# A change to a kernel

A Trainium2 kernel in Tile for eight cores. Each change is traced through the code before it is run; then its result is given, and at the end why.

## The reference

~~~python
import numpy as np
import jax
import jax.numpy as jnp
def _softmax(x, axis=-1):
    return jax.nn.softmax(x, axis=axis)
def _gelu(x):
    return jax.nn.gelu(x, approximate=True)
def _silu(x):
    return jax.nn.silu(x)
def _sigmoid(x):
    return jax.nn.sigmoid(x)
def _layernorm(x, axis=-1, eps=1e-05):
    m = jnp.mean(x, axis=axis, keepdims=True)
    v = jnp.var(x, axis=axis, keepdims=True)
    return (x - m) / jnp.sqrt(v + eps)
def _scatter_add(tgt, idx, src, axis=0):
    return tgt.at[idx].add(src)
def _segment_sum(src, seg, n):
    return jax.ops.segment_sum(src, seg, n)
kernel_name = 'mk_prb_d1_jaxref_r4_5a2ba7'
def setup_float32(seed: int=0):
    np.random.seed(seed)
    _w = jnp.asarray
    def _L0_attn_setup():
        import jax, jax.numpy as jnp
        import numpy as np
        DIM = 512
        N_HEADS = 16
        KV_RANK = 128
        NOPE = 128
        ROPE = 64
        VDIM = 128
        QK_HEAD = NOPE + ROPE
        THETA = 10000.0
        EPS = 1e-06
        SCALE = QK_HEAD ** (-0.5)
        NEG_INF = -1e+30
        def precompute_freqs(seq_len, head_dim, theta=THETA):
            freqs = 1.0 / theta ** (np.arange(0, head_dim, 2, dtype=np.float32) / head_dim)
            ang = np.outer(np.arange(seq_len, dtype=np.float32), freqs)
            return (jnp.asarray(np.cos(ang)), jnp.asarray(np.sin(ang)))
        def apply_rope(x, cos, sin):
            x2 = x.reshape(*x.shape[:-1], -1, 2)
            x0, x1 = (x2[..., 0], x2[..., 1])
            c = cos[None, :, None, :]
            s = sin[None, :, None, :]
            r0 = x0 * c - x1 * s
            r1 = x0 * s + x1 * c
            return jnp.stack([r0, r1], axis=-1).reshape(x.shape)
        def rmsnorm(x, w, eps=EPS):
            rms = jnp.sqrt(jnp.mean(x * x, axis=-1, keepdims=True) + eps)
            return x / rms * w
        key = jax.random.key(0)
        ks = jax.random.split(key, 5)
        B, S = (2, 512)
        sc = lambda n: 1.0 / np.sqrt(n)
        return {'x': jax.random.normal(ks[0], (B, S, DIM), jnp.float32), 'wq': jax.random.normal(ks[1], (N_HEADS * QK_HEAD, DIM), jnp.float32) * sc(DIM), 'wkv_a': jax.random.normal(ks[2], (KV_RANK + ROPE, DIM), jnp.float32) * sc(DIM), 'wkv_b': jax.random.normal(ks[3], (N_HEADS * (NOPE + VDIM), KV_RANK), jnp.float32) * sc(KV_RANK), 'wo': jax.random.normal(ks[4], (DIM, N_HEADS * VDIM), jnp.float32) * sc(N_HEADS * VDIM), 'kv_norm_w': jnp.ones((KV_RANK,), jnp.float32)}
    _L0_attn_in = _L0_attn_setup()
    def _L0_ffn_setup():
        import jax, jax.numpy as jnp
        import numpy as np
        B, S, D_IN, D_OUT = (4, 512, 512, 512)
        EPS = 1e-10
        key = jax.random.key(0)
        kx, kw, kb = jax.random.split(key, 3)
        x = jax.random.normal(kx, (B, S, D_IN), dtype=jnp.float32)
        weight = jax.random.normal(kw, (D_OUT, D_IN), dtype=jnp.float32) * 0.02
        bias = jax.random.normal(kb, (D_OUT,), dtype=jnp.float32) * 0.02
        return {'x': x, 'weight': weight, 'bias': bias}
    _L0_ffn_in = _L0_ffn_setup()
    _d = {'L0_attn_x': _L0_attn_in['x'], 'L0_attn_wq': _L0_attn_in['wq'], 'L0_attn_wkv_a': _L0_attn_in['wkv_a'], 'L0_attn_wkv_b': _L0_attn_in['wkv_b'], 'L0_attn_wo': _L0_attn_in['wo'], 'L0_attn_kv_norm_w': _L0_attn_in['kv_norm_w'], 'L0_ffn_weight': _L0_ffn_in['weight'], 'L0_ffn_bias': _L0_ffn_in['bias']}
    _x0 = _d['L0_attn_x']
    _d['L0_attn_x'] = jax.random.normal(jax.random.fold_in(jax.random.key(0), 1), (1, 2048, 512), dtype=_x0.dtype)
    del _x0
    return _d
def reference_float32(L0_attn_x, L0_attn_wq, L0_attn_wkv_a, L0_attn_wkv_b, L0_attn_wo, L0_attn_kv_norm_w, L0_ffn_weight, L0_ffn_bias):
    def _L0_attn_ref(x, wq, wkv_a, wkv_b, wo, kv_norm_w):
        import jax, jax.numpy as jnp
        import numpy as np
        DIM = 512
        N_HEADS = 16
        KV_RANK = 128
        NOPE = 128
        ROPE = 64
        VDIM = 128
        QK_HEAD = NOPE + ROPE
        THETA = 10000.0
        EPS = 1e-06
        SCALE = QK_HEAD ** (-0.5)
        NEG_INF = -1e+30
        def precompute_freqs(seq_len, head_dim, theta=THETA):
            freqs = 1.0 / theta ** (np.arange(0, head_dim, 2, dtype=np.float32) / head_dim)
            ang = np.outer(np.arange(seq_len, dtype=np.float32), freqs)
            return (jnp.asarray(np.cos(ang)), jnp.asarray(np.sin(ang)))
        def apply_rope(x, cos, sin):
            x2 = x.reshape(*x.shape[:-1], -1, 2)
            x0, x1 = (x2[..., 0], x2[..., 1])
            c = cos[None, :, None, :]
            s = sin[None, :, None, :]
            r0 = x0 * c - x1 * s
            r1 = x0 * s + x1 * c
            return jnp.stack([r0, r1], axis=-1).reshape(x.shape)
        def rmsnorm(x, w, eps=EPS):
            rms = jnp.sqrt(jnp.mean(x * x, axis=-1, keepdims=True) + eps)
            return x / rms * w
        B, S, _ = x.shape
        cos, sin = precompute_freqs(S, ROPE)
        q = (x @ wq.T).reshape(B, S, N_HEADS, QK_HEAD)
        q_nope, q_pe = (q[..., :NOPE], q[..., NOPE:])
        q_pe = apply_rope(q_pe, cos, sin)
        kv = x @ wkv_a.T
        kv_lat, k_pe = (kv[..., :KV_RANK], kv[..., KV_RANK:])
        k_pe = apply_rope(k_pe[:, :, None, :], cos, sin)[:, :, 0, :]
        wkv_b_h = wkv_b.reshape(N_HEADS, NOPE + VDIM, KV_RANK)
        q_lat = jnp.einsum('bshd,hdc->bshc', q_nope, wkv_b_h[:, :NOPE])
        kv_cache = rmsnorm(kv_lat, kv_norm_w)
        scores = (jnp.einsum('bshc,btc->bsht', q_lat, kv_cache) + jnp.einsum('bshr,btr->bsht', q_pe, k_pe)) * SCALE
        causal = jnp.tril(jnp.ones((S, S), bool))
        scores = jnp.where(causal[None, :, None, :], scores, NEG_INF)
        attn = jax.nn.softmax(scores, axis=-1)
        out_lat = jnp.einsum('bsht,btc->bshc', attn, kv_cache)
        out = jnp.einsum('bshc,hdc->bshd', out_lat, wkv_b_h[:, NOPE:])
        return out.reshape(B, S, N_HEADS * VDIM) @ wo.T
    def _L0_ffn_ref(x, weight, bias):
        import jax, jax.numpy as jnp
        import numpy as np
        B, S, D_IN, D_OUT = (4, 512, 512, 512)
        EPS = 1e-10
        scale = jnp.mean(jnp.abs(weight))
        w_t = jnp.clip(jnp.round(weight / (scale + EPS)), -1.0, 1.0)
        w_ste = weight + jax.lax.stop_gradient(w_t * scale - weight)
        return jnp.einsum('bsi,oi->bso', x, w_ste) + bias
    x = L0_attn_x
    xn = _layernorm(x, axis=-1)
    x = x + _L0_attn_ref(xn, L0_attn_wq, L0_attn_wkv_a, L0_attn_wkv_b, L0_attn_wo, L0_attn_kv_norm_w) + _L0_ffn_ref(xn, L0_ffn_weight, L0_ffn_bias)
    return x
_drawn_inputs = setup_float32
def setup_float32(seed=0):
    import zlib
    import numpy as np
    out = dict(_drawn_inputs(seed))
    spreads = {'L0_attn_kv_norm_w': (1.0, 0.2)}
    factors = {'L0_ffn_bias': 3.017}
    for name, (base, spread) in spreads.items():
        noise = np.random.default_rng([zlib.crc32(name.encode()), seed]).standard_normal(out[name].shape)
        drawn = base * np.exp(spread * noise) if base else spread * noise
        out[name] = jnp.asarray(drawn.astype(out[name].dtype))
    for name, factor in factors.items():
        out[name] = (out[name] * factor).astype(out[name].dtype)
    return out
def setup_inputs():
    return {k: jnp.asarray(v).astype(jnp.bfloat16) for k, v in setup_float32(0).items()}
def reference(**inputs):
    out = reference_float32(**{k: v.astype(jnp.float32) for k, v in inputs.items()})
    return jax.tree.map(lambda v: v.astype(jnp.bfloat16), out)
~~~

## The kernel

This version passes the check below. Lines that stand in the diff are not repeated here, as marked.

~~~python
import numpy as np
import concourse.bass as bass
from concourse import mybir
BF = mybir.dt.bfloat16
F32 = mybir.dt.float32
ALU = mybir.AluOpType
ACTF = mybir.ActivationFunctionType
AX = mybir.AxisListType
ET = mybir.EngineType
S, D, H = 2048, 512, 16
NOPE, ROPE, KV = 128, 64, 128
QKH = NOPE + ROPE
SCALE = float(QKH ** -0.5)
GROUPS = [list(range(8))]
def input_shard_spec():
    ax = ("core_a", "core_b", "hbm")
    return {"L0_attn_wo": (None, ax), "L0_attn_wq": (ax, None), "L0_attn_wkv_b": (ax, None)}
def _tables():
    bf = mybir.dt.np(BF)
    freqs = 1.0 / 10000.0 ** (np.arange(0, ROPE, 2, dtype=np.float32) / ROPE)
    ang = np.outer(np.arange(S, dtype=np.float32), freqs).astype(np.float32)
    cos, sin = np.cos(ang), np.sin(ang)
    c2 = np.repeat(cos, 2, axis=1)
    s2 = np.repeat(sin, 2, axis=1)
    s2[:, 0::2] *= -1.0
    cr = c2.reshape(256, 8, 64)
    sr = s2.reshape(256, 8, 64)
    qt = np.zeros((8, 128, 2, 256), np.float32)
    kt = np.zeros((8, 128, 2, 2, 64), np.float32)
    for r in range(8):
        for u in range(2):
            qt[r, 64 * u:64 * u + 64, 0] = cr[:, r].T
            qt[r, 64 * u:64 * u + 64, 1] = sr[:, r].T
        kt[r, :, 0] = cr[:, r].reshape(2, 128, 64).transpose(1, 0, 2)
        kt[r, :, 1] = sr[:, r].reshape(2, 128, 64).transpose(1, 0, 2)
    mask = np.zeros((8, 128, 16), np.float32)
    for r in range(8):
        for rr in range(8):
            for i in range(16):
                for ii in range(16):
                    mask[r, rr * 16 + i, ii] = 1.0 if (8 * i + rr) <= (8 * ii + r) else 0.0
    ident = np.eye(128, dtype=np.float32)
    perm = np.zeros((128, 128), np.float32)
    for p in range(128):
        perm[p, p ^ 1] = 1.0
    cst = np.concatenate([ident, perm], axis=1)
    pos = (8 * np.arange(128).reshape(8, 1, 16) + np.arange(8).reshape(1, 8, 1)).reshape(1024).astype(np.float32)
    own = (8 * np.arange(128).reshape(1, 128, 1) + np.arange(8).reshape(8, 1, 1)).astype(np.float32)
    return qt.astype(bf), kt, mask.astype(bf), cst.astype(bf), pos, own
def kernel(tc, ins, outs):
    with tc.manual_schedule():
        _kernel(tc, ins, outs)
def _kernel(tc, ins, outs):
    nc = tc.nc
    x, wq = ins["L0_attn_x"], ins["L0_attn_wq"]
    wkva, wkvb, wo = ins["L0_attn_wkv_a"], ins["L0_attn_wkv_b"], ins["L0_attn_wo"]
    kvw, fw, fb = ins["L0_attn_kv_norm_w"], ins["L0_ffn_weight"], ins["L0_ffn_bias"]
    out = outs[0]
    qt_np, kt_np, mask_np, cst_np, pos_np, own_np = _tables()
    qt_d = nc.inline_tensor(qt_np, name="qtab")
    kt_d = nc.inline_tensor(kt_np, name="ktab")
    mask_d = nc.inline_tensor(mask_np, name="masktab")
    cst_d = nc.inline_tensor(cst_np, name="csttab")
    pos_d = nc.inline_tensor(pos_np, name="postab")
    own_d = nc.inline_tensor(own_np, name="owntab")
    with tc.sbuf_pool(name="sb", bufs=1) as sb, tc.psum_pool(name="ps", bufs=1) as pp:
        def T(shape, dt, name, bufs=1):
            return sb.tile(shape, dt, name=name, tag=name, bufs=bufs)
        def PS(tag, shape, dt=F32):
            return pp.tile(shape, dt, name="ps_" + tag, tag=tag, bufs=2 if tag == "sc" else 1)
        cst = T([128, 256], BF, "cst")
        ident, perm = cst[:, 0:128], cst[:, 128:256]
        wbo = T([128, 2, 2, 128], BF, "wbo")
        wqn = T([128, 2, 512], BF, "wqn")
        wqp = T([128, 512], BF, "wqp")
        wa = T([128, 2, 512], BF, "wa")
        x_sb = T([128, 2, 512], BF, "x_sb")
        kt = T([128, 2, 2, 64], F32, "kt")
        qt = T([128, 2, 256], BF, "qt")
        mask = T([128, 16], BF, "mask")
        kvw_b = T([128, 128], BF, "kvw_b")
        wo_sb = T([128, 4, 256], BF, "wo_sb")
        fw_sb = T([128, 4, 512], BF, "fw_sb")
        fb_b = T([128, 512], BF, "fb_b")
        wqv = wq[:, :].rearrange("(h e) i -> e h i", e=QKH)
        nc.scalar.dma_start(out=wbo[:], in_=wkvb[:, :].rearrange("(h two d) k -> d h two k", h=2, two=2))
        nc.scalar.dma_start(out=wqn[:], in_=wqv[0:128])
        nc.scalar.dma_start(out=cst[:], in_=cst_d[:, :])
        pid = nc.sync.partition_id()
        xv = x[0].rearrange("(b p r) d -> r p b d", b=2, r=8)
        nc.sync.dma_start(out=x_sb[:], in_=xv[bass.ds(pid, 1)][0])
        nc.gpsimd.dma_start(out=wqp[0:64], in_=wqv[128:192, 0])
        nc.gpsimd.dma_start(out=wqp[64:128], in_=wqv[128:192, 1])
        nc.gpsimd.dma_start(out=wa[:, 0], in_=wkva[0:128, :])
# ... lines 95 to 105 stand in the diff
        nc.vector.memset(ones[:], 1.0)
        nc.vector.memset(onesf[:], 1.0)
        nc.vector.memset(mhalf[:], -0.5)
        wp = [T([128, 8, 512], BF, "wp%d" % u) for u in range(2)]
        wqpT = T([128, 8, 512], BF, "wqpT")
        kall = T([128, 8, 512], BF, "kall")
        wov = T([128, 8, 1024], BF, "wov")
        ccm = tc.collective(replica_groups=GROUPS, shared_outs=[wp[0][:], wp[1][:], wqpT[:], kall[:], wov[:]], sems=5)
        cc = ccm.__enter__()
        def bcast(k, dst, src):
# ... lines 116 to 127 stand in the diff
            nc.tensor.transpose(pt[:, 128 * k:128 * k + 128], wqp[:, 128 * k:128 * k + 128], ident)
        nc.scalar.copy(wqpm[:], pt[:])
        w_wp0 = bcast(0, wp[0], wpm[0])
        w_wp1 = bcast(1, wp[1], wpm[1])
        w_pe = bcast(2, wqpT, wqpm)
        waT = T([128, 4, 192], BF, "waT")
        pt = PS("y", [128, 4, 256], BF)
        for k in range(4):
            nc.tensor.transpose(pt[:, k, 0:128], wa[:, 0, 128 * k:128 * k + 128], ident)
            nc.tensor.transpose(pt[:, k, 128:192], wa[0:64, 1, 128 * k:128 * k + 128], ident[0:64, 0:64])
        nc.scalar.copy(waT[:], pt[:, :, 0:192])
        st = T([128, 2, 6], F32, "st")
        mv = T([128, 2, 2], F32, "mv")
        rstd = T([128, 2], F32, "rstd")
        xn = T([128, 2, 512], BF, "xn")
        xnT = T([128, 4, 256], BF, "xnT")
        for b in range(2):
            nc.vector.bn_stats(out=st[:, b], in_=x_sb[:, b])
        for b in range(2):
            nc.vector.bn_aggr(out=mv[:, b], in_=st[:, b])
        nc.vector.tensor_single_scalar(rstd[:], mv[:, :, 1], 1e-5, ALU.add)
# ... lines 149 to 160 stand in the diff
                nc.tensor.transpose(pt[:, k], xn[:, b, 128 * k:128 * k + 128], ident)
            if b == 0:
                nc.vector.tensor_copy(xnT[:, :, 0:128], pt[:])
            else:
                nc.scalar.copy(xnT[:, :, 128:256], pt[:])
        kvp = PS("av", [128, 2, 512])
        for b in range(2):
            for k in range(4):
                nc.tensor.matmul(kvp[:, b, 0:192], xnT[:, k, 128 * b:128 * b + 128], waT[:, k], start=k == 0, stop=k == 3)
        ss = T([128, 2], F32, "ss")
        junk = T([128, 2048], F32, "junk")
        rr = T([128, 2], F32, "rr")
        kvn = T([128, 2, 128], BF, "kvn")
        kr1 = T([128, 2, 64], F32, "kr1")
        kr2 = T([128, 2, 64], F32, "kr2")
# ... lines 176 to 215 stand in the diff
                for k in range(4):
# ... lines 217 to 240 stand in the diff
                p = 4 * c2 + jj
# ... lines 242 to 292 stand in the diff
                madd = T([128, 16], F32, "madd")
                nc.sync.dma_start(out=thr[:], in_=own_d[:, :, :][bass.ds(pid, 1)][0])
# ... lines 295 to 303 stand in the diff
                for q in range(8):
                    u, p = q // 4, 4 * un["g"] + q % 4
                    hs = slice(64 * u, 64 * u + 64)
                    for c in range(nch):
                        ps = PS("l", [128, 512])
                        nc.tensor.matmul(ps[:], qT[:, 8 * u + p, a:a + 128], kT[:, 0, 4 * c:4 * c + 4].rearrange("c j r i -> c (j r i)"), start=True, stop=False)
                        nc.tensor.matmul(ps[:], qpe[hs, p, a:a + 128], kT[hs, 1, 4 * c:4 * c + 4].rearrange("c j r i -> c (j r i)"), start=False, stop=True)
                        d = c - (nch - 2)
                        if d >= 0:
                            nc.vector.tensor_tensor(ps[:], ps[:], pos[:, 512 * d:512 * d + 512], ALU.add)
                        nc.vector.tensor_reduce(mx[:, q, c:c + 1], ps[:], AX.X, ALU.max)
                m = T([128, 8], F32, "m", bufs=2)
                nc.vector.tensor_reduce(m[:], mx[:, :, 0:nch], AX.X, ALU.max)
# ... lines 317 to 400 stand in the diff
                bad = T([128, 1], F32, "bad")
                lf = lall[:].rearrange("p a b -> p (a b)")
                nc.vector.tensor_single_scalar(ok[:], lf, LOW, ALU.is_ge)
                nc.vector.tensor_single_scalar(ok2[:], lf, HIGH, ALU.is_le)
# ... lines 405 to 410 stand in the diff
                fa = T([128, 8, 8], F32, "fa")
                nc.vector.tensor_copy(fm[:], fp[:, 0:1].to_broadcast([128, 8]))
                with tc.collective(replica_groups=GROUPS, shared_outs=[fa[:]], sems=1) as c2:
                    (rs,) = c2.sems
                    inc = c2.remote_dma_broadcast_einops(fa[:], fm[:], remote_sem=rs, repeat="R p f -> S p R f")
                    c2.wait_inc(rs, inc, acquire=[fa[:]])
# ... lines 417 to 456 stand in the diff
            nc.vector.memset(fr[:], 1.0)
        flag = nc.values_load(fr[0:1, 0:1].bitcast(mybir.dt.int32))
        with tc.If(flag != 0):
            attend(True)
~~~

## The check

Each version is built for the chip and then run in the instruction-level simulator with its race detector on. The run must end, and the outputs must be finite and agree with the reference within bounds. A version can fail by a data race, a semaphore race, a deadlock, NaN or inf, wrong values, a read of memory that it has not written, or a refusal by the build. The simulator fills memory that was never written with NaN and refuses most reads of bytes that still belong to an earlier tile. Tile gives a tile its slot at its first write; tiles of one tag take their slots in the order in which the code first writes them, while other ready work may be reordered; a deadlock over slots is found when the kernel is built.

## Change 1, to the kernel above

~~~diff
--- before.py
+++ after.py
@@ -95,11 +95,6 @@
         nc.gpsimd.dma_start(out=wa[0:64, 1], in_=wkva[128:192, :])
         nc.sync.dma_start(out=kt[:], in_=kt_d[:, :, :, :, :][bass.ds(pid, 1)][0])
         nc.sync.dma_start(out=kvw_b[:], in_=kvw[:].unsqueeze(0).to_broadcast([128, 128]))
-        nc.sync.dma_start(out=fw_sb[:], in_=fw[:, :].rearrange("(b p) i -> p b i", p=128))
-        nc.sync.dma_start(out=wo_sb[:], in_=wo[:, :].rearrange("(b p) e -> p b e", p=128))
-        nc.sync.dma_start(out=qt[:], in_=qt_d[:, :, :, :][bass.ds(pid, 1)][0])
-        nc.sync.dma_start(out=mask[:], in_=mask_d[:, :, :][bass.ds(pid, 1)][0])
-        nc.sync.dma_start(out=fb_b[:], in_=fb[:].unsqueeze(0).to_broadcast([128, 512]))
         ones = T([128, 128], BF, "ones")
         onesf = T([128, 128], F32, "onesf")
         mhalf = T([128, 2], F32, "mhalf")
@@ -116,12 +111,11 @@
             inc = cc.remote_dma_broadcast_einops(dst[:], src[:], remote_sem=cc.sems[k], repeat="R p f -> S p R f")
             return lambda: cc.wait_inc(cc.sems[k], inc, acquire=[dst[:]])
         wpm = [T([128, 512], BF, "wpm%d" % u) for u in range(2)]
-        pw = PS("sc", [128, 2, 4, 128])
         for u in range(2):
+            pw = PS("sc", [128, 4, 128])
             for k in range(4):
-                nc.tensor.matmul(pw[:, u, k], wqn[:, u, 128 * k:128 * k + 128], wbo[:, u, 0], start=True, stop=True)
-        nc.vector.tensor_copy(wpm[0][:], pw[:, 0].rearrange("p k c -> p (k c)"))
-        nc.scalar.copy(wpm[1][:], pw[:, 1].rearrange("p k c -> p (k c)"))
+                nc.tensor.matmul(pw[:, k], wqn[:, u, 128 * k:128 * k + 128], wbo[:, u, 0], start=True, stop=True)
+            (nc.scalar.copy if u == 0 else nc.vector.tensor_copy)(wpm[u][:], pw[:].rearrange("p k c -> p (k c)"))
         wqpm = T([128, 512], BF, "wqpm")
         pt = PS("l", [128, 512], BF)
         for k in range(4):
@@ -149,12 +143,6 @@
         nc.gpsimd.tensor_tensor(rstd[:], rstd[:], mhalf[:], ALU.pow)
         for b in range(2):
             nc.vector.tensor_scalar(xn[:, b], x_sb[:, b], mv[:, b, 0:1], rstd[:, b:b + 1], ALU.subtract, ALU.mult)
-        woT = T([128, 2, 512], BF, "woT")
-        pt = PS("l", [128, 2, 512], BF)
-        for hh in range(2):
-            for b in range(4):
-                nc.tensor.transpose(pt[:, hh, 128 * b:128 * b + 128], wo_sb[:, b, 128 * hh:128 * hh + 128], ident)
-        nc.scalar.copy(woT[:], pt[:])
         for b in range(2):
             pt = PS("sc", [128, 4, 128], BF)
             for k in range(4):
@@ -176,40 +164,20 @@
         kpe = T([128, 2, 2, 64], BF, "kpe")
         for b in range(2):
             nc.scalar.activation(junk[:, 0:128], kvp[:, b, 0:128], ACTF.Square, accum_out=ss[:, b:b + 1])
-        nc.vector.tensor_scalar(rr[:], ss[:], 1.0 / 128.0, 1e-6, ALU.mult, ALU.add)
-        nc.gpsimd.tensor_tensor(rr[:], rr[:], mhalf[:], ALU.pow)
         kp = kvp[:, :, 128:192]
         kp2 = kp.rearrange("p b (k two) -> p b k two", two=2)
         kr2v = kr2[:].rearrange("p b (k two) -> p b k two", two=2)
         sv = kt[:, 1].rearrange("p b (k two) -> p b k two", two=2)
         nc.vector.tensor_tensor(kr1[:], kp, kt[:, 0], ALU.mult)
+        nc.vector.tensor_scalar(rr[:], ss[:], 1.0 / 128.0, 1e-6, ALU.mult, ALU.add)
+        nc.gpsimd.tensor_tensor(rr[:], rr[:], mhalf[:], ALU.pow)
         nc.vector.tensor_tensor(kr2v[:, :, :, 0], kp2[:, :, :, 1], sv[:, :, :, 0], ALU.mult)
         nc.vector.tensor_tensor(kr2v[:, :, :, 1], kp2[:, :, :, 0], sv[:, :, :, 1], ALU.mult)
         nc.vector.tensor_tensor(kpe[:], kr1[:].unsqueeze(2).to_broadcast([128, 2, 2, 64]), kr2[:].unsqueeze(2).to_broadcast([128, 2, 2, 64]), ALU.add)
         for b in range(2):
             nc.vector.scalar_tensor_tensor(kvn[:, b], kvp[:, b, 0:128], rr[:, b:b + 1], kvw_b[:], ALU.mult, ALU.mult)
-        pv = PS("sc", [128, 2, 512])
-        for hh in range(2):
-            nc.tensor.matmul(pv[:, hh], wbo[:, hh, 1], woT[:, hh], start=True, stop=True)
-        wvm = T([128, 1024], BF, "wvm")
-        nc.scalar.copy(wvm[:], pv[:].rearrange("p h o -> p (h o)"))
-        kmine = T([128, 512], BF, "kmine")
-        pt = PS("l", [128, 4, 128], BF)
-        for b in range(2):
-            nc.tensor.transpose(pt[:, 2 + b], kpe[:, b].rearrange("p u e -> p (u e)"), ident)
-        for b in range(2):
-            nc.tensor.transpose(pt[:, b], kvn[:, b], ident)
-        nc.vector.tensor_copy(kmine[:], pt[:].rearrange("p a t -> p (a t)"))
-        w_k = bcast(3, kall, kmine)
-        w_ov = bcast(4, wov, wvm)
-        w_wp0()
-        w_wp1()
-        w_pe()
-        w_k()
-        w_ov()
-        ccm.__exit__(None, None, None)
         qT = T([128, 16, 256], BF, "qT")
-        for c4 in range(4):
+        def qchunk(c4):
             pq = PS("sc", [128, 4, 256])
             for jj in range(4):
                 u, p = divmod(4 * c4 + jj, 8)
@@ -217,24 +185,38 @@
                     nc.tensor.matmul(pq[:, jj], wp[u][:, p, 128 * k:128 * k + 128], xnT[:, k], start=k == 0, stop=k == 3)
             nc.vector.tensor_copy(qT[:, 4 * c4:4 * c4 + 2], pq[:, 0:2])
             nc.scalar.copy(qT[:, 4 * c4 + 2:4 * c4 + 4], pq[:, 2:4])
-        fwf = fw_sb[:].rearrange("p b i -> p (b i)")
-        ab = T([128, 1], F32, "ab")
-        nc.scalar.activation(junk[:], fwf, ACTF.Abs, accum_out=ab[:])
-        pb = PS("y", [128, 512])
-        nc.tensor.matmul(pb[:, 0:1], onesf[:], ab[:], start=True, stop=True)
-        scl = T([128, 3], F32, "scl")
-        nc.vector.tensor_single_scalar(scl[:, 0:1], pb[:, 0:1], 1.0 / (512 * 512), ALU.mult)
-        nc.vector.tensor_scalar(scl[:, 1:2], scl[:, 0:1], 1e-10, 0.5, ALU.add, ALU.mult)
-        nc.vector.tensor_single_scalar(scl[:, 2:3], scl[:, 1:2], -1.0, ALU.mult)
-        wneg = T([128, 2048], BF, "wneg")
-        wt = T([128, 2048], BF, "wt")
-        nc.vector.tensor_scalar(wneg[:], fwf, scl[:, 2:3], None, ALU.is_lt)
-        nc.vector.tensor_scalar(wt[:], fwf, scl[:, 1:2], None, ALU.is_gt)
-        nc.vector.tensor_tensor(wt[:], wt[:], wneg[:], ALU.subtract)
+        w_wp0()
+        qchunk(0)
+        kmine = T([128, 512], BF, "kmine")
+        pt = PS("l", [128, 4, 128], BF)
+        for b in range(2):
+            nc.tensor.transpose(pt[:, 2 + b], kpe[:, b].rearrange("p u e -> p (u e)"), ident)
+        for b in range(2):
+            nc.tensor.transpose(pt[:, b], kvn[:, b], ident)
+        nc.vector.tensor_copy(kmine[:], pt[:].rearrange("p a t -> p (a t)"))
+        w_k = bcast(3, kall, kmine)
+        w_wp1()
+        w_pe()
+        w_k()
+        nc.gpsimd.dma_start(out=wo_sb[:], in_=wo[:, :].rearrange("(b p) e -> p b e", p=128))
+        nc.gpsimd.dma_start(out=fw_sb[:], in_=fw[:, :].rearrange("(b p) i -> p b i", p=128))
+        nc.gpsimd.dma_start(out=fb_b[:], in_=fb[:].unsqueeze(0).to_broadcast([128, 512]))
+        nc.sync.dma_start(out=qt[:], in_=qt_d[:, :, :, :][bass.ds(pid, 1)][0])
+        nc.sync.dma_start(out=mask[:], in_=mask_d[:, :, :][bass.ds(pid, 1)][0])
+        qchunk(1)
+        qchunk(2)
+        qchunk(3)
+        kT = T([128, 2, 16, 8, 16], BF, "kT")
+        for a in range(2):
+            for hj in range(2):
+                src = kall[:, :, 256 * a + 128 * hj:256 * a + 128 * hj + 128].rearrange("c r (j i) -> c j r i", i=16)
+                nc.vector.tensor_copy(kT[:, a, 8 * hj:8 * hj + 8], src)
+        def kblk(a, j):
+            return kT[:, a, j].rearrange("c r i -> c (r i)")
         qr = T([128, 8, 256], BF, "qr")
         qa = T([128, 8, 256], BF, "qa")
         qpe = T([128, 8, 256], BF, "qpe")
-        for c2 in range(2):
+        def qpe_proj(c2):
             pq = PS("sc", [128, 4, 256])
             sl = slice(4 * c2, 4 * c2 + 4)
             for jj in range(4):
@@ -242,51 +224,83 @@
                 for k in range(4):
                     nc.tensor.matmul(pq[:, jj], wqpT[:, p, 128 * k:128 * k + 128], xnT[:, k], start=k == 0, stop=k == 3)
             nc.scalar.copy(qr[:, sl], pq[:])
+            nc.vector.tensor_tensor(qa[:, sl], qr[:, sl], qt[:, 0:1].to_broadcast([128, 4, 256]), ALU.mult)
+        def qpe_rot(c2):
+            for hf in range(2):
+                sl = slice(4 * c2 + 2 * hf, 4 * c2 + 2 * hf + 2)
+                pq2 = PS("l" if hf == 0 else "y", [128, 2, 256])
+                nc.tensor.matmul(pq2[:], perm, qr[:, sl], start=True, stop=True)
+                nc.vector.tensor_tensor(qpe[:, sl], pq2[:], qt[:, 1:2].to_broadcast([128, 2, 256]), ALU.mult)
+                nc.vector.tensor_tensor(qpe[:, sl], qpe[:, sl], qa[:, sl], ALU.add)
+        qpe_proj(0)
+        qpe_proj(1)
+        kvt = T([128, 16, 128], BF, "kvt")
+        pt = PS("sc", [128, 16, 128], BF)
+        qpe_rot(0)
+        for j in range(16):
+            nc.tensor.transpose(pt[:, j], kblk(0, j), ident)
+        nc.scalar.copy(kvt[:], pt[:])
+        woT = T([128, 2, 512], BF, "woT")
+        wvm = T([128, 1024], BF, "wvm")
+        ab = T([128, 1], F32, "ab")
+        scl = T([128, 3], F32, "scl")
+        wneg = T([128, 2048], BF, "wneg")
+        wt = T([128, 2048], BF, "wt")
         wtT = T([128, 4, 512], BF, "wtT")
-        for k in range(4):
-            pt = PS("l" if k % 2 == 0 else "y", [128, 512], BF)
+        xb = T([128, 2, 512], F32, "xb")
+        fwf = fw_sb[:].rearrange("p b i -> p (b i)")
+        def fill_woT():
+            pt = PS("av", [128, 2, 512], BF)
+            for hh in range(2):
+                for b in range(4):
+                    nc.tensor.transpose(pt[:, hh, 128 * b:128 * b + 128], wo_sb[:, b, 128 * hh:128 * hh + 128], ident)
+            nc.vector.tensor_copy(woT[:], pt[:])
+        def fill_wov():
+            pv = PS("av", [128, 2, 512])
+            for hh in range(2):
+                nc.tensor.matmul(pv[:, hh], wbo[:, hh, 1], woT[:, hh], start=True, stop=True)
+            nc.vector.tensor_copy(wvm[:], pv[:].rearrange("p h o -> p (h o)"))
+            bcast(4, wov, wvm)()
+            ccm.__exit__(None, None, None)
+            for b in range(2):
+                nc.gpsimd.tensor_tensor(xb[:, b], x_sb[:, b], fb_b[:], ALU.add)
+        def fill_abs():
+            nc.scalar.activation(junk[:], fwf, ACTF.Abs, accum_out=ab[:])
+        def fill_scale():
+            pb = PS("l", [128, 512])
+            nc.tensor.matmul(pb[:, 0:1], onesf[:], ab[:], start=True, stop=True)
+            nc.vector.tensor_single_scalar(scl[:, 0:1], pb[:, 0:1], 1.0 / (512 * 512), ALU.mult)
+            nc.vector.tensor_scalar(scl[:, 1:2], scl[:, 0:1], 1e-10, 0.5, ALU.add, ALU.mult)
+            nc.vector.tensor_single_scalar(scl[:, 2:3], scl[:, 1:2], -1.0, ALU.mult)
+            nc.vector.tensor_scalar(wneg[:], fwf, scl[:, 2:3], scl[:, 0:1], ALU.is_lt, ALU.mult)
+        def fill_tern():
+            nc.vector.tensor_scalar(wt[:], fwf, scl[:, 1:2], scl[:, 0:1], ALU.is_gt, ALU.mult)
+        def fill_tern2():
+            nc.vector.tensor_tensor(wt[:], wt[:], wneg[:], ALU.subtract)
+        def fill_wtT(k):
+            pt = PS("l", [128, 512], BF)
             for b in range(4):
                 nc.tensor.transpose(pt[:, 128 * b:128 * b + 128], wt[:, 512 * b + 128 * k:512 * b + 128 * k + 128], ident)
-            nc.scalar.copy(wtT[:, k], pt[:])
-        for c2 in range(2):
-            sl = slice(4 * c2, 4 * c2 + 4)
-            pq2 = PS("sc", [128, 4, 256])
-            for jj in range(0, 4, 2):
-                nc.tensor.matmul(pq2[:, jj:jj + 2], perm, qr[:, 4 * c2 + jj:4 * c2 + jj + 2], start=True, stop=True)
-            nc.vector.tensor_tensor(qa[:, sl], qr[:, sl], qt[:, 0:1].to_broadcast([128, 4, 256]), ALU.mult)
-            nc.vector.tensor_tensor(qpe[:, sl], pq2[:], qt[:, 1:2].to_broadcast([128, 4, 256]), ALU.mult)
-            nc.vector.tensor_tensor(qpe[:, sl], qpe[:, sl], qa[:, sl], ALU.add)
-        kT = T([128, 2, 16, 8, 16], BF, "kT")
-        for a in range(2):
-            for hj in range(2):
-                src = kall[:, :, 256 * a + 128 * hj:256 * a + 128 * hj + 128].rearrange("c r (j i) -> c j r i", i=16)
-                nc.vector.tensor_copy(kT[:, a, 8 * hj:8 * hj + 8], src)
-        def kblk(a, j):
-            return kT[:, a, j].rearrange("c r i -> c (r i)")
-        xb = T([128, 2, 512], F32, "xb")
-        base = T([128, 2, 512], F32, "base")
-        pf = PS("av", [128, 2, 512])
-        for b in range(2):
-            nc.gpsimd.tensor_tensor(xb[:, b], x_sb[:, b], fb_b[:], ALU.add)
-            for k in range(4):
-                nc.tensor.matmul(pf[:, b], xnT[:, k, 128 * b:128 * b + 128], wtT[:, k], start=k == 0, stop=k == 3)
-        kvt = T([128, 16, 128], BF, "kvt")
-        pt = PS("sc", [128, 16, 128], BF)
-        for j in range(16):
-            nc.tensor.transpose(pt[:, j], kblk(0, j), ident)
-        nc.scalar.copy(kvt[:, 0:8], pt[:, 0:8])
-        nc.vector.tensor_copy(kvt[:, 8:16], pt[:, 8:16])
-        for b in range(2):
-            nc.vector.scalar_tensor_tensor(base[:, b], pf[:, b], scl[:, 0:1], xb[:, b], ALU.mult, ALU.add)
+            nc.vector.tensor_copy(wtT[:, k], pt[:])
         LOW, HIGH = 1e-20, 1e20
         lall = T([128, 4, 8], F32, "lall")
         ov = out[0].rearrange("(c p r) o -> c p r o", c=2, r=8)
         def attend(safe):
-            units = []
+            units, slots = [], []
             for ch in (1, 0):
                 for g in range(2):
-                    units.append(dict(i=len(units), ch=ch, g=g, nb=8 * (ch + 1), p={}))
-            batches = [(un, (j, j + 1)) for un in units for j in range(0, un["nb"], 2)]
+                    un = dict(i=len(units), ch=ch, g=g)
+                    units.append(un)
+                    d = 8 * ch
+                    groups = [(j,) for j in range(d + 1)] + [(d + 1, d + 7), (d + 2, d + 6), (d + 3, d + 5), (d + 4,)]
+                    un["last"] = len(slots) + len(groups) - 1
+                    for gi, js in enumerate(groups):
+                        blks, off = [], 0
+                        for j in js:
+                            o = max(0, 16 * (j - d))
+                            blks.append((j, o, 128 - o, off, j >= d))
+                            off += 4 * (128 - o)
+                        slots.append(dict(un=un, blks=blks, n=off, first=gi == 0, last=gi == len(groups) - 1))
             if safe:
                 thr = T([128, 1], F32, "thr")
                 pos = T([128, 1024], F32, "junk")
@@ -295,9 +309,6 @@
                 nc.sync.dma_start(out=pos[:], in_=pos_d[:].unsqueeze(0).to_broadcast([128, 1024]))
                 nc.vector.tensor_scalar(pos[:], pos[:], thr[:, 0:1], -1e30, ALU.is_gt, ALU.mult)
                 nc.vector.tensor_scalar(madd[:], mask[:], -1.0, 1e30, ALU.add, ALU.mult)
-            def rows(un, j):
-                a = 128 * un["ch"]
-                return max(a, 16 * j) - a
             def rowmax(un):
                 a, nch = 128 * un["ch"], 2 * (un["ch"] + 1)
                 mx = T([128, 8, 4], F32, "mx", bufs=2)
@@ -317,84 +328,97 @@
                 nc.vector.tensor_single_scalar(m[:], m[:], -1.0, ALU.mult)
                 un["nm"] = T([128, 8, 128], BF, "nm", bufs=2)
                 nc.vector.tensor_tensor(un["nm"][:], ident.unsqueeze(1).to_broadcast([128, 8, 128]), m[:].unsqueeze(2).to_broadcast([128, 8, 128]), ALU.mult)
-            def nope(un, j):
-                g, a, o = un["g"], 128 * un["ch"], rows(un, j)
-                sc = PS("sc", [128, 2, 4, 128])
-                for u in range(2):
-                    nc.tensor.matmul(sc[:, u, :, o:], kblk(0, j), qT[:, 8 * u + 4 * g:8 * u + 4 * g + 4, a + o:a + 128], start=True, stop=False)
-                    if safe:
-                        nc.tensor.matmul(sc[:, u, :, o:], ones[:], un["nm"][:, 4 * u:4 * u + 4, o:], start=False, stop=False)
-                return sc
-            def rope(un, j, sc):
-                g, a, o = un["g"], 128 * un["ch"], rows(un, j)
-                for u in range(2):
-                    hs = slice(64 * u, 64 * u + 64)
-                    nc.tensor.matmul(sc[:, u, :, o:], kblk(1, j)[hs], qpe[hs, 4 * g:4 * g + 4, a + o:a + 128], start=False, stop=True)
-            def soft(un, j, sc):
-                a, o = 128 * un["ch"], rows(un, j)
-                pt = T([128, 2, 4, 128], BF, "pT", bufs=7)
-                if safe and 16 * j >= a:
-                    sv8 = sc[:].rearrange("p u q s -> p (u q) s")[:, :, o:o + 16]
-                    nc.vector.tensor_tensor(sv8, sv8, madd[:].unsqueeze(1).to_broadcast([128, 8, 16]), ALU.add)
-                nc.scalar.activation(pt[:, :, :, o:], sc[:, :, :, o:], ACTF.Exp, scale=SCALE)
-                if 16 * j >= a and not safe:
-                    pv8 = pt[:].rearrange("p u q s -> p (u q) s")[:, :, o:o + 16]
-                    nc.vector.tensor_tensor(pv8, pv8, mask[:].unsqueeze(1).to_broadcast([128, 8, 16]), ALU.mult)
-                un["p"][j] = pt
-                if j == 0:
+            def nope(sl):
+                un = sl["un"]
+                g, a = un["g"], 128 * un["ch"]
+                sc = PS("sc", [128, 2, 512])
+                for j, o, w, off, diag in sl["blks"]:
+                    for u in range(2):
+                        dst = sc[:, u, off:off + 4 * w]
+                        nc.tensor.matmul(dst, kblk(0, j), qT[:, 8 * u + 4 * g:8 * u + 4 * g + 4, a + o:a + 128], start=True, stop=False, skip_group_check=True)
+                        if safe:
+                            nc.tensor.matmul(dst, ones[:], un["nm"][:, 4 * u:4 * u + 4, o:], start=False, stop=False, skip_group_check=True)
+                sl["sc"] = sc
+            def rope(sl):
+                un = sl["un"]
+                g, a = un["g"], 128 * un["ch"]
+                for j, o, w, off, diag in sl["blks"]:
+                    for u in range(2):
+                        hs = slice(64 * u, 64 * u + 64)
+                        nc.tensor.matmul(sl["sc"][:, u, off:off + 4 * w], kblk(1, j)[hs], qpe[hs, 4 * g:4 * g + 4, a + o:a + 128], start=False, stop=True, skip_group_check=True)
+            def soft(sl):
+                un, sc, n = sl["un"], sl["sc"], sl["n"]
+                pt = T([128, 2, 512], BF, "pT", bufs=9)
+                sl["p"] = pt
+                def view(t, w, off):
+                    return t[:, :, off:off + 4 * w].rearrange("p u (q s) -> p u q s", q=4)
+                if safe:
+                    for j, o, w, off, diag in sl["blks"]:
+                        if diag:
+                            v = view(sc, w, off)[:, :, :, 0:16]
+                            for u in range(2):
+                                nc.vector.tensor_tensor(v[:, u], v[:, u], madd[:].unsqueeze(1).to_broadcast([128, 4, 16]), ALU.add)
+                nc.scalar.activation(pt[:, :, 0:n], sc[:, :, 0:n], ACTF.Exp, scale=SCALE)
+                if sl["first"]:
                     un["acc"] = T([128, 2, 4, 128], BF, "acc", bufs=2)
-                    nc.vector.tensor_copy(un["acc"][:], pt[:])
-                else:
+                for j, o, w, off, diag in sl["blks"]:
+                    v = view(pt, w, off)
+                    if diag and not safe:
+                        nc.vector.tensor_tensor(v[:, :, :, 0:16], v[:, :, :, 0:16], mask[:].unsqueeze(1).unsqueeze(1).to_broadcast([128, 2, 4, 16]), ALU.mult)
                     ac = un["acc"]
-                    nc.vector.tensor_tensor(ac[:, :, :, o:], ac[:, :, :, o:], pt[:, :, :, o:], ALU.add)
-            def av(un, j):
-                if j == 0:
+                    if j == 0:
+                        nc.vector.tensor_copy(ac[:], v)
+                    else:
+                        nc.vector.tensor_tensor(ac[:, :, :, o:], ac[:, :, :, o:], v, ALU.add)
+            def av(sl):
+                un = sl["un"]
+                if sl["first"]:
                     un["av"] = PS("av", [128, 2, 4, 128])
-                o = rows(un, j)
-                for u in range(2):
-                    nc.tensor.matmul(un["av"][:, u, :, o:], kvt[:, j], un["p"][j][:, u, :, o:], start=j == 0, stop=j == un["nb"] - 1, skip_group_check=True)
+                for j, o, w, off, diag in sl["blks"]:
+                    for u in range(2):
+                        nc.tensor.matmul(un["av"][:, u, :, o:], kvt[:, j], sl["p"][:, u, off:off + 4 * w].rearrange("p (q s) -> p q s", q=4), start=j == 0, stop=sl["last"], skip_group_check=True)
+                if sl["last"]:
+                    un["ob"] = T([128, 2, 4, 128], BF, "ob", bufs=2)
+                    nc.scalar.copy(un["ob"][:], un["av"][:])
             def norm1(un):
                 i = un["i"]
                 lp = PS("l", [128, 8])
                 for q in range(8):
                     nc.tensor.matmul(lp[:, q:q + 1], un["acc"][:, q // 4, q % 4], ones[:, 0:1], start=True, stop=True)
                 nc.vector.tensor_copy(lall[:, i], lp[:])
-                rc = T([128, 8], F32, "rc", bufs=2)
-                nc.vector.reciprocal(rc[:], lall[:, i])
-                dg = T([128, 8, 128], BF, "dg", bufs=2)
-                nc.vector.tensor_tensor(dg[:], ident.unsqueeze(1).to_broadcast([128, 8, 128]), rc[:].unsqueeze(2).to_broadcast([128, 8, 128]), ALU.mult)
-                un["dg"] = dg
-            def norm2(un):
-                rb = T([128, 2, 512], F32, "rb", bufs=1)
+                rc = T([128, 8], BF, "rc", bufs=2)
+                with nc.allow_low_precision("bf16 weights"):
+                    nc.vector.reciprocal(rc[:], lall[:, i])
+                un["dg"] = T([128, 8, 128], BF, "dg", bufs=2)
                 for u in range(2):
-                    rp = PS("l", [128, 512])
-                    nc.tensor.matmul(rp[:], ones[:], un["dg"][:, 4 * u:4 * u + 4].rearrange("p q s -> p (q s)"), start=True, stop=True)
-                    nc.scalar.copy(rb[:, u], rp[:])
-                un["rb"] = rb
-            def norm3(un):
-                un["on"] = T([128, 2, 4, 128], BF, "on", bufs=2)
-                for u in range(2):
-                    nc.vector.tensor_tensor(un["on"][:, u], un["av"][:, u], un["rb"][:, u].rearrange("p (q s) -> p q s", q=4), ALU.mult)
+                    nc.vector.tensor_tensor(un["dg"][:, 4 * u:4 * u + 4], ident.unsqueeze(1).to_broadcast([128, 4, 128]), rc[:, 4 * u:4 * u + 4].unsqueeze(2).to_broadcast([128, 4, 128]), ALU.mult)
+            def norm2(un, u, tag="l"):
+                if u == 0:
+                    un["on"] = T([128, 2, 4, 128], BF, "on", bufs=2)
+                rp = PS(tag, [128, 512])
+                nc.tensor.matmul(rp[:], ones[:], un["dg"][:, 4 * u:4 * u + 4].rearrange("p q s -> p (q s)"), start=True, stop=True)
+                nc.vector.tensor_tensor(un["on"][:, u], un["ob"][:, u], rp[:].rearrange("p (q s) -> p q s", q=4), ALU.mult)
             ystate = {}
-            def oproj(un):
+            def ffn(ch):
+                y = ystate[ch] = PS("y", [128, 512])
+                for k in range(4):
+                    nc.tensor.matmul(y[:], xnT[:, k, 128 * ch:128 * ch + 128], wtT[:, k], start=k == 0, stop=False)
+            def oproj(un, u, cols=None):
                 ch, g = un["ch"], un["g"]
-                if g == 0:
-                    ystate[ch] = PS("y", [128, 512])
                 y = ystate[ch]
-                for u in range(2):
-                    for pq_ in range(4):
-                        p = 4 * g + pq_
-                        nc.tensor.matmul(y[:], un["on"][:, u, pq_], wov[:, p, 512 * u:512 * u + 512],
-                                         start=(g == 0 and u == 0 and pq_ == 0), stop=(g == 1 and u == 1 and pq_ == 3))
-                if g == 1:
-                    ym = T([128, 512], BF, "ym", bufs=2)
-                    nc.vector.tensor_tensor(ym[:], y[:], base[:, ch], ALU.add)
-                    ya = T([128, 8, 512], BF, "ya", bufs=2)
-                    with tc.collective(replica_groups=GROUPS, shared_outs=[ya[:]], sems=1) as c2:
-                        (rs,) = c2.sems
-                        inc = c2.remote_dma_broadcast_einops(ya[:], ym[:], remote_sem=rs, repeat="R p f -> S p R f")
-                        c2.wait_inc(rs, inc, acquire=[ya[:]])
-                    nc.sync.dma_start(out=ov[ch], in_=ya[:])
+                for pq_ in range(4):
+                    p = 4 * g + pq_
+                    nc.tensor.matmul(y[:], un["on"][:, u, pq_], wov[:, p, 512 * u:512 * u + 512],
+                                     start=False, stop=(g == 1 and u == 1 and pq_ == 3))
+            def finish(ch):
+                ym = T([128, 512], BF, "ym", bufs=2)
+                nc.vector.tensor_tensor(ym[:], ystate[ch][:], xb[:, ch], ALU.add)
+                ya = T([128, 8, 512], BF, "ya", bufs=2)
+                with tc.collective(replica_groups=GROUPS, shared_outs=[ya[:]], sems=1) as c2:
+                    (rs,) = c2.sems
+                    inc = c2.remote_dma_broadcast_einops(ya[:], ym[:], remote_sem=rs, repeat="R p f -> S p R f")
+                    c2.wait_inc(rs, inc, acquire=[ya[:]])
+                nc.sync.dma_start(out=ov[ch], in_=ya[:])
             def flags():
                 ok = T([128, 32], F32, "ok")
                 ok2 = T([128, 32], F32, "ok2")
@@ -405,6 +429,8 @@
                 nc.vector.tensor_tensor(ok[:], ok[:], ok2[:], ALU.mult)
                 nc.vector.tensor_reduce(bad[:], ok[:], AX.X, ALU.add)
                 nc.vector.tensor_single_scalar(bad[:], bad[:], 31.5, ALU.is_lt)
+                return bad
+            def flags2(bad):
                 fp = PS("l", [128, 8])
                 nc.tensor.matmul(fp[:, 0:1], onesf[:], bad[:], start=True, stop=True)
                 fm = T([128, 8], F32, "fm")
@@ -417,40 +443,69 @@
                 fr = T([128, 1], F32, "fr")
                 nc.vector.tensor_reduce(fr[:], fa[:].rearrange("p r f -> p (r f)"), AX.X, ALU.max)
                 return fr
-            nbt = len(batches)
-            fr = None
-            for i in range(nbt + 3):
-                cur = batches[i] if i < nbt else None
-                lag = batches[i - 2] if 2 <= i < nbt + 2 else None
-                first = lag is not None and lag[1][0] == 0
-                tiles = {}
-                if safe and cur and cur[1][0] == 0:
-                    rowmax(cur[0])
-                if lag and not first:
-                    av(lag[0], lag[1][0])
-                if cur:
-                    tiles[0] = nope(cur[0], cur[1][0])
-                if lag and not first:
-                    av(lag[0], lag[1][1])
-                if cur:
-                    tiles[1] = nope(cur[0], cur[1][1])
-                    for k in range(2):
-                        rope(cur[0], cur[1][k], tiles[k])
-                    for k in range(2):
-                        soft(cur[0], cur[1][k], tiles[k])
-                if first:
-                    av(lag[0], lag[1][0])
-                    av(lag[0], lag[1][1])
-                if 1 <= i <= nbt and batches[i - 1][1][1] == batches[i - 1][0]["nb"] - 1:
-                    norm1(batches[i - 1][0])
-                    if batches[i - 1][0]["i"] == 3 and not safe:
-                        fr = flags()
-                if lag and lag[1][1] == lag[0]["nb"] - 1:
-                    norm2(lag[0])
-                    norm3(lag[0])
-                if 3 <= i and batches[i - 3][1][1] == batches[i - 3][0]["nb"] - 1:
-                    oproj(batches[i - 3][0])
-            return fr
+            nit = len(slots) // 2
+            fills, post = {}, {}
+            def at(d, i, f, *args):
+                d.setdefault(i, []).append(lambda: f(*args))
+            if not safe:
+                at(fills, 0, fill_woT)
+                at(fills, 1, fill_wov)
+                at(fills, 1, qpe_rot, 1)
+                at(post, 2, fill_abs)
+                at(fills, 4, fill_scale)
+                at(post, 4, fill_tern)
+                at(post, 5, fill_tern2)
+                for k in range(4):
+                    at(fills, 6, fill_wtT, k) if k < 2 else at(fills, 7, fill_wtT, k)
+            at(fills, 8, ffn, 1)
+            for un in units[:3]:
+                e = un["last"] // 2
+                at(post, e + 1, norm1, un)
+                at(fills, e + 2, norm2, un, 0)
+                at(fills, e + 3, norm2, un, 1)
+                at(fills, e + 3, oproj, un, 0)
+                at(fills, e + 4, oproj, un, 1)
+                if un["i"] == 1:
+                    at(fills, e + 4, finish, 1)
+                    at(fills, e + 5, ffn, 0)
+            backlog, last_av = [], None
+            for i in range(nit + 2):
+                cur = slots[2 * i:2 * i + 2] if i < nit else []
+                if safe:
+                    for sl in cur:
+                        if sl["first"]:
+                            rowmax(sl["un"])
+                if i >= 2:
+                    backlog += slots[2 * (i - 2):2 * (i - 2) + 2]
+                done, stop = 0, False
+                while backlog and (done < 3 or i >= nit):
+                    if i < nit and done and backlog[0]["first"]:
+                        break
+                    av(backlog.pop(0))
+                    done += 1
+                for f in fills.pop(i, []):
+                    f()
+                for sl in cur:
+                    nope(sl)
+                for sl in cur:
+                    rope(sl)
+                for f in post.pop(i, []):
+                    f()
+                for sl in cur:
+                    soft(sl)
+            assert not backlog
+            un = units[3]
+            norm1(un)
+            for i in sorted(fills):
+                for f in fills[i]:
+                    f()
+            norm2(un, 0)
+            norm2(un, 1, "sc")
+            bad = None if safe else flags()
+            oproj(un, 0)
+            oproj(un, 1)
+            finish(0)
+            return None if safe else flags2(bad)
         FORCE = False
         fr = attend(False)
         if FORCE:
~~~

### Trace

1. The hunks in order.
 - Five loads (fw_sb, wo_sb, qt, mask, fb_b) leave the head of the sync queue.
 - `pw` becomes two one-bank "sc" tiles; the copy engines swap.
 - The early woT block ("l") is removed.
 - The rr arithmetic moves after kr1; the pv/wvm block leaves; kmine, its broadcast and the waits move below `qchunk(0)`.
 - The five loads return after `w_k()`; q-rope is split into `qpe_proj` ("sc") and `qpe_rot` ("l", "y").
 - FFN and wo preparation become fills using "av" and "l"; `base` is gone and `xb` stays.
 - `attend` works on slots: `sc` is [128, 2, 512], and diagonal blocks are packed in pairs.
 - soft/av use packed offsets; pT has 9 buffers, `ob` is new, rc is BF.
 - ffn accumulates into "y" ahead of oproj; flags is split; a fills/post schedule drives the loop.

2. PSUM space. "sc" is 2 x 4 KiB, "av" 4 KiB, "l" 2 KiB and "y" 2 KiB: 4 + 2 + 1 + 1 = 8 banks, exactly the partition's 16 KiB. The largest new tiles, `PS("av", [128, 2, 512], BF)` and the 16x128 BF "sc" tile, stay inside their slots. SBUF loses rb and base (4 KiB each) and gains two pT and two ob (8 KiB): no meaningful growth.

3. Are moved reads preceded by writers? wo_sb, fw_sb and fb_b are loaded after `w_k()`, before fill_woT, fill_abs and the xb add. qt is loaded before `qpe_proj(0)`, mask before soft. `qchunk(0)` and `qchunk(1)` read wp[0] only, whose wait `w_wp0()` stands before; wp[1] is first read by `qchunk(2)`, after `w_wp1()`. wqpT and kall have `w_pe()` and `w_k()`. wov is waited for in `bcast(4, wov, wvm)()` at trip 1, and its first reader is oproj at trip 9. No uncovered read is found.

4. Slots by hand. For ch=1, d=8: nine single blocks 0..8, then (9,15), (10,14), (11,13), (12): 13 slots. For ch=0, d=0: (0), (1,7), (2,6), (3,5), (4): 5 slots. The total is 36 and nit = 18. Last slots are 12, 25, 30, 35, so e = 6, 12, 15 for the first three units. Widths: (d+1, d+7) is 4·112 + 4·16 = 512; (d+2, d+6) is 384 + 128; (d+3, d+5) is 320 + 192; (d+4) is 256. Nothing exceeds one bank per u.

5. Can a fill read before its producer? At trip 8 the backlog is slots 12, 13; av(12) runs, then `backlog[0]["first"]` breaks, and un0's ob is written by `sl["last"]`. Fills at 8 run ffn(1), then norm2(un0, 0), whose dg came from norm1 in post 7. oproj follows at 9 and 10. Trip 14 has slots 24, 25 for un1, and norm2 is at 14. finish(1) is at 16 and ffn(0) at 17, so "y" is reused after its reader in code order. un2's last slot 30 is consumed at 17, with norm2 at 17. Trips 18 and 19 drain the remainder, and the final `assert not backlog` holds.

6. Could slots deadlock? After av at trip i, pT holds about slots 2i-4 to 2i+1, six of nine at most. acc for un2 begins at trip 13, long after norm1(un0) at trip 7. "av" is used by fill_woT at 0, fill_wov at 1 and un0 at trip 2, each read before the next write. "l" has one slot, and each use is followed by its evacuating read before the next tile. No cycle appears.

7. Operand legality. The mask product has three free dims [2, 4, 16]. `nc.vector.tensor_scalar(wneg[:], fwf, scl[:, 2:3], scl[:, 0:1], ...)` has two F32 pointer scalars, sharing a dtype. GpSimd adds x_sb and fb_b, both SBUF. rc in BF is under `allow_low_precision`. norm2 has one PSUM input (rp), with ob in SBUF. Folding the scale into BF wt costs under half a percent on the FFN term: not the question.

8. What do the written bits do in a packed slot? Take ch=1, slot (9,15). nope issues, in order: j=9, u=0 into `sc[:, 0, 0:448]` with `start=True`; j=9, u=1 into bank 1; then j=15, u=0 into `sc[:, 0, 448:512]`, again `start=True, stop=False`; then u=1. Each `sc[:, u]` is 512 F32 = 2 KiB, one bank, and all 128 partitions are written. By the Trainium skill's page "PSUM — Partial Sum Buffer", a first matmul clears the bits of the whole bank over the quadrants it writes, not only its own columns. The start of block 15 therefore clears the bits of columns 0:448 while block 9's group is still open.

9. Does anything close that? rope comes afterwards: `nc.tensor.matmul(sl["sc"][:, u, off:off + 4 * w], kblk(1, j)[hs], ..., start=False, stop=True, skip_group_check=True)`. For j=9 the bits on 0:448 are clear, so rope overwrites: block 9's scores become rope only and the nope product is lost. For j=15 the bits are still set, so it adds correctly. `skip_group_check=True` only names a check to be skipped; no printed line restores bits. TensorE writes land in issue order, so this occurs on every schedule. The same happens to j = d+2 and d+3; single-block slots are sound.

10. Is the same hazard in av? There only `start=j == 0`, into the full 512 columns of each u bank, and later blocks use start=False on set bits: correct. In norm1 each one-column group is finished before the next start, so clearing bits is harmless.

11. Size of the error. Three of eight diagonal blocks in each half, all heads, take weights exp(SCALE·rope) instead of exp(SCALE·(nope+rope)). With unit-scale projections the nope part has a standard deviation near sqrt(128)/sqrt(192) = 0.8, so individual weights change by factors around two. Rows 128 to 1023 lose up to nearly half of their correct weighting. Everything is finite and the exponentials are moderate, so lall stays within LOW and HIGH and the safe path is not entered. The attention term is smaller than x, so a loose bound could hide part of it.

12. Forecast: no race, missing wait, unwritten read or slot cycle was found. The certain fault is the second `start=True` in a bank with an open group, dropping the nope scores of blocks d+1, d+2, d+3. Finite wrong values are expected, the remaining doubt being the width of the bounds.

Verdict before the run: it gives wrong values (chance of passing: 14 in 100).

### Result

The version gave wrong values.

~~~text
AssertionError: relative error 4.242242e-02 > 2e-2
assert 0.04242241617538847 < 0.02
~~~

## Trying a fix

Steps 8 and 9 found this fault: the second `start=True` in `nope` costs the pair slots their first block's nope scores, finite values that fit the relative error 4.242242e-02 against 2e-2. A repair must start each bank once per slot, at its first block, where `off` is 0.

~~~diff
--- before.py
+++ after.py
@@ -336,5 +336,5 @@
                     for u in range(2):
                         dst = sc[:, u, off:off + 4 * w]
-                        nc.tensor.matmul(dst, kblk(0, j), qT[:, 8 * u + 4 * g:8 * u + 4 * g + 4, a + o:a + 128], start=True, stop=False, skip_group_check=True)
+                        nc.tensor.matmul(dst, kblk(0, j), qT[:, 8 * u + 4 * g:8 * u + 4 * g + 4, a + o:a + 128], start=off == 0, stop=False, skip_group_check=True)
                         if safe:
                             nc.tensor.matmul(dst, ones[:], un["nm"][:, 4 * u:4 * u + 4, o:], start=False, stop=False, skip_group_check=True)
~~~

The first block's start clears the bits of the whole bank and sets only its own columns. The second block's nope matmul finds clear bits on its disjoint columns and overwrites; both rope matmuls, and the `ones` matmuls of the safe path, then add. Each `u` has its own bank and its own start at `off` 0. Space, tiles and order stay the same. The remaining risk is a smaller value error from bf16 `rc` or scaled `wt`, which looks well inside 2e-2. Chance of passing: 92 in 100.

The patched version passed the check.

The run confirms that starting each bank once per slot, at `off` 0, removes the failure; the patched version was not run on a chip. The patch cures the fault: the first block's nope and rope products now add. The packing and the order of the matmuls stay as in change 1, and nothing is given up. The try's "must" is too strong: a second start is harmless once every accumulating matmul of the first block has been issued, so issuing the first block's rope matmuls before the second block's nope matmul into the same bank would also keep the sums. The passing run does not isolate the rounding of `rc` or of the scaled `wt`.

## Why change 1 failed

The rule that decides the case is on the Trainium skill's PSUM page: a first matmul clears the written bits of its whole bank over the quadrants it writes, but no data. Before change 1 every block had an `sc` tile of its own, with one bank per u, so no second start met an open group. The page reports this clearing as measured on trn2, without an error, so a chip would be harmed too.

The trace in hindsight. The forecast was right; steps 8 and 9 decided it. Four steps contain false words.

Step 1: "the waits move below `qchunk(0)`". `w_wp0()` stands above `qchunk(0)`, as step 3 says; only the other waits come later.

Step 2: the two tiles named are not the "largest new tiles". The BF "av" tile takes 2 KiB, while the F32 `pv` that moves to "av" takes 4 KiB and fills its slot; the 16x128 BF "sc" tile already stood in the kernel before the change. The bank count holds.

Step 6: pT "holds about slots 2i-4 to 2i+1". The av calls of trip i consume 2i-4 and 2i-3, so 2i-2 to 2i+1 remain after soft: four, or five when a unit's first slot is held back, as slot 13 is at trip 8.

Step 11: "Rows 128 to 1023 lose up to nearly half". Row 511 has 384 of its 512 keys in blocks 1 to 3, three quarters; rows 1152 to 2047 are hit as well, at most 384 of 1536 keys in row 1535.

The result settles the doubt about the bounds: the error exceeds them about twofold. Whether the safe path was entered was not tested separately.

To carry over. When a change packs several accumulation groups into one 2 KiB PSUM bank, check whether a later `start=True` is issued there, on a 32-partition quadrant that both groups write, while an earlier group still awaits an accumulating matmul. Disjoint columns do not protect the earlier partial sum; different quadrants do.
